# A change to a kernel

A Trainium2 kernel in raw Bass. Each change is traced through the code before it is run; then its result is given, and at the end why.

## The inputs

The reference program's inputs, by name, type and shape:

~~~text
x: float32 [64, 256, 256]
ctx_768: float32 [64, 120, 192]
L0_xattn_Wq: float32 [256, 256]
L0_xattn_Wk: float32 [192, 256]
L0_xattn_Wv: float32 [192, 256]
L0_xattn_Wo: float32 [256, 256]
L0_xattn_bo: float32 [256]
L0_ffn_ln1_g: float32 [256]
L0_ffn_ln1_b: float32 [256]
L0_ffn_w1: float32 [1024, 256]
L0_ffn_b1: float32 [1024]
L0_ffn_ln2_g: float32 [1024]
L0_ffn_ln2_b: float32 [1024]
L0_ffn_w2: float32 [256, 1024]
L0_ffn_b2: float32 [256]
~~~

## The kernel

This version passes the check below. Parts that the changes do not touch are left out, as marked.

~~~python
from contextlib import ExitStack
import numpy as np
import concourse.bass as bass
from concourse import mybir
P = 128
ALU = mybir.AluOpType
ACT = mybir.ActivationFunctionType
AX = mybir.AxisListType
F32 = mybir.dt.float32
F16 = mybir.dt.float16
BF16 = mybir.dt.bfloat16
HEADS = 8
# ... lines 13 to 15 left out
MAGIC = 12582912.0
HALF_ONE = 1536.0
MAGIC_H = MAGIC + float(0x6600)
def live(b, n):
    return not isinstance(b, int) or 0 <= b < n
# ... lines 21 to 23 left out
def steps(eng, first, last, skew_first, skew_last, body, unroll=2, aside={}):
# ... lines 25 to 32 left out
    for i in range(skew_last, last):
# ... lines 34 to 36 left out
def xattn_ffn(nc, KV, x, x_t, ctx_t_in, wq, wk, wv, wo, bo, ln1_g, ln1_b, w1, b1, ln2_g, ln2_b, w2, b2, out):
    NB, ROWS, D = x.shape
    KP = ctx_t_in.shape[3]
    F = w1.shape[2]
    T = ROWS // P
    C = D // P
    FC = F // P
    HD = D // HEADS
# ... lines 45 to 48 left out
    NBIAS = 6
# ... lines 50 to 52 left out
    with ExitStack() as ctx:
# ... lines 54 to 57 left out
        banks = ctx.enter_context(nc.psum_tensor("banks", [P, 8, 512], F32))
        bank = [banks[:, n, :] for n in range(4)]
# ... lines 60 to 62 left out
        ident_b = sb("ident_b", [P, P], BF16)
        ones = sb("ones", [P, P])
# ... lines 65 to 69 left out
        wq_c = sb("wq_c", [P, C, D])
        wo_sb = sb("wo_sb", [P, C, D])
        w_kv = sb("w_kv", [P, 3, D])
        bo_bc = sb("bo_bc", [P, D])
        neg_half = sb("neg_half", [P, 2 * T])
        w1_t = sb("w1_t", [P, C, F], BF16)
        w2_t = sb("w2_t", [P, FC, D], BF16)
# ... lines 77 to 79 left out
        g1_bc = sb("g1_bc", [P, D])
        b1n_bc = sb("b1n_bc", [P, D])
        b2_bc = sb("b2_bc", [P, D])
        eps_t = sb("eps_t", [P, T])
        inv_d3 = sb("inv_d3", [P, T])
        hq = sb("hq", [P, 4, T, D], BF16)
# ... lines 86 to 121 left out
        xr_loaded = [sem(f"xr_loaded{r}") for r in range(4)]
        x1_stored = [sem(f"x1_stored{r}") for r in range(4)]
# ... lines 124 to 129 left out
        kvq_ps = sem("kvq_ps")
# ... lines 131 to 142 left out
        log_done = sem("log_done")
        inv_done = sem("inv_done")
        on_done = sem("on_done")
        y_ps = sem("y_ps")
        xr_done = sem("xr_done")
# ... lines 148 to 156 left out
        h_affine = sem("h_affine")
# ... lines 158 to 161 left out
        hq_done = sem("hq_done")
        hq_cast = sem("hq_cast")
        turned = [sem(f"turned{r}") for r in range(4)]
        y_p = bank[0].rearrange("p (t n) -> p t n", t=T)
        sum_p = bank[0].rearrange("p (c n) -> p c n", c=C)
        o_p = bank[1].rearrange("p (c n) -> p c n", c=C)
        r_first_p = bank[0][:, 0:ROWS]
        r_next_p = bank[1][:, 0:ROWS]
        nmt_first_p = bank[0][:, ROWS:ROWS + P // 2].bitcast(F16)
        nmt_second_p = bank[0][:, 0:P // 2].bitcast(F16)
        nmt_p = bank[3][:, 0:P // 2].bitcast(F16)
        proj = banks[:, 2:4, :]
        k_p = bank[2][:, 0:C * KP].rearrange("p (c n) -> p c n", c=C)
        v_p = bank[3][0:KV, 0:D]
# ... lines 176 to 179 left out
        w2s_p = bank[3][:, 0:D]
# ... lines 181 to 188 left out
        o_t = sb("o_t", [P, 2, C, ROWS])
        xr = sb("xr", [P, 4, T, D])
        h = sb("h", [P, 4, T, D])
        f_st = sb("f_st", [P, 2, T, 6])
        f_mv = sb("f_mv", [P, 2, T, 2])
# ... lines 194 to 202 left out
        w2_sum = sb("w2_sum", [P, D], BF16)
# ... lines 204 to 218 left out
        gains_loaded = sem("gains_loaded")
# ... lines 220 to 237 left out
        part_centred = sem("part_centred")
        part_done = sem("part_done")
# ... lines 240 to 262 left out
        x_in = sb("x_in", [P, 2, T, D], scope=early_mem)
        xt = sb("xt", [P, 2, C, ROWS], scope=early_mem)
        x_sq = sb("x_sq", [P, 2, T, D], BF16, scope=early_mem)
        x1_sq = sb("x1_sq", [P, 2, T, D], BF16, scope=early_mem)
# ... lines 267 to 269 left out
        w2_raw = sb("w2_raw", [P, FC, D], scope=early_mem)
        b1_cols = sb("b1_cols", [P, F // P], scope=early_mem)
        b1_part = sb("b1_part", [P, 3, F // P], BF16, scope=early_mem)
        wq_sb = sb("wq_sb", [P, C, D], scope=early_mem)
# ... lines 274 to 276 left out
        g2_bc = sb("g2_bc", [P, F], scope=ffn_mem)
# ... lines 278 to 286 left out
        v_sb = sb("v_sb", [KV, 4, D], scope=late_mem)
# ... lines 288 to 291 left out
        g_t = sb("g_t", [P, 4, T, FC, P], F16, scope=ffn_mem)
# ... lines 293 to 299 left out
        late_res = hq[:, 0:2, :, :].rearrange("p r t n -> p (r t n)").bitcast(F32).rearrange("p (t n) -> p t n", t=T)
        b2n_p = banks[:, 0:T, :].rearrange("p t n -> p (t n)")
        y2_tiles = [bank[2][:, 0:D], bank[3][:, 0:D]]
        y2_first = [bank[0][:, 0:D], bank[1][:, 0:D]]
# ... lines 304 to 311 left out
        def left(b):
            return min(b, NB) if isinstance(b, int) else b
        with nc.Block() as block:
            @block.sync
            def _(sp):
                def load_rows():
                    for dst, src in ((g1_bc, ln1_g), (b1n_bc, ln1_b), (b2_bc, b2)):
                        sp.dma_start(dst[:, :], src.rearrange("(a n) -> a n", a=1).to_broadcast([P, D])).then_inc(rows_load, 16)
# ... lines 320 to 335 left out
                def load_last():
                    sp.dma_start(wo_sb[:, :, :], wo.rearrange("(c p) n -> p c n", p=P)).then_inc(s_load, 16)
                    sp.dma_start(bo_bc[:, :], bo.rearrange("(a n) -> a n", a=1).to_broadcast([P, D])).then_inc(s_load, 16)
                def load_gains():
                    sp.wait_ge(x_ssq, NB * T)
                    for dst, src in ((g2_bc, ln2_g), (b2n_bc, ln2_b)):
                        sp.wait_ge(kvq_ps, NB)
                        sp.dma_start(dst[:, :], src.rearrange("(a n) -> a n", a=1).to_broadcast([P, F])).then_inc(gains_loaded, 16)
# ... lines 344 to 361 left out
                def turn_rows(b, r):
                    sp.wait_ge(hq_cast, b + 1)
                    sp.dma_start(h_t[:, b, :, :], hq[:, r, :, :].rearrange("p t n -> p (t n)"), transpose=True).then_inc(turned[r], 16)
# ... lines 365 to 373 left out
                def attn(i, n):
# ... lines 375 to 392 left out
                        store_r(b, q)
                    if live(b, NB) and not (isinstance(i, int) and i <= -2):
                        load_turned(b, q)
                    b, r = i - 1, (n + 3) % 4
                    if live(b, NB):
# ... lines 398 to 404 stand in the diff
                sp.wait_ge(bias_load, 16 * HC)
                def ffn(j, n):
                    b, p = j - 2, n % 2
                    after(sp, y2_ps, (b - 3) * T)
                    for t in range(T):
                        sp.wait_ge(gq_done, b * T + t + 1)
                        sp.dma_start(g_t[:, b % 4, t, :, :], nq[:, p, t, :], transpose=True).then_inc(g_turned[p][t], 16)
                    if n % 2 == 0 and live(j + 4, NB):
                        turn_bias(j + 4, n // 2)
# ... lines 414 to 417 left out
                steps(sp, 2, NB - 1, FFN_L0, NB - 4, ffn, 4, {FFN_L0 - 1: scales_split})
                def store_last(b, t, count):
                    sp.wait_ge(last_out, count)
                    sp.dma_start(out[b].rearrange("(p t) n -> p t n", p=P)[:, t, :], xr[:, b % 4, t, :]).then_inc(last_stored, 16)
                for n, b in enumerate((NB - 2, NB - 1)):
                    for t in range(T):
                        store_last(b, t, n * T + t + 1)
                sp.wait_ge(last_stored, 16 * (2 * T + 2))
                for r in range(4):
                    sp.wait_ge(x1_stored[r], NB * 4)
                for r in range(4):
                    sp.wait_ge(stored[r], NB * 4 - 16)
            @block.gpsimd
            def _(pool):
                for n, m in enumerate((ident_h, ident_b)):
                    pool.memset(m[:, :], 0.0).then_inc(s_id, 1)
                    pool.wait_ge(s_id, 2 * n + 1)
                    pool.affine_select(out=m[:, :], in_=m[:, :], compare_op=ALU.not_equal, fill=1.0,
                                       base=0, pattern=[[-1, P]], channel_multiplier=1).then_inc(s_id, 1)
                for m, value in ((neg_half, -0.5), (eps_t, LN_EPS), (inv_d3, 1.0 / D ** 3),
                                 (var_mul, (1.0 + LN_EPS) / D), (var_add, LN_EPS * LN_EPS)):
# ... lines 439 to 453 left out
                def round_weight(n):
                    m, raw = weight_part(n)
                    pool.wait_ge(mean_done, 2)
                    pool.wait_ge(h_affine, W_STEP + 12 + 2 * n)
                    pool.tensor_scalar(raw, raw, w_inv[:, m:m + 1], MAGIC, ALU.mult, ALU.add).then_inc(w_rounded, 1)
                def clamp_weight(n):
                    m, raw = weight_part(n)
                    pool.wait_ge(w_rounded, n + 1)
                    pool.wait_ge(h_affine, W_STEP + 13 + 2 * n)
                    pool.tensor_scalar(raw, raw, MAGIC + 1.0, MAGIC - 1.0, ALU.min, ALU.max).then_inc(w_clamped, 1)
                weight_steps = {W_STEP + 14 + 2 * n: (lambda n=n: round_weight(n)) for n in range(4)}
                weight_steps.update({W_STEP + 15 + 2 * n: (lambda n=n: clamp_weight(n)) for n in range(4)})
                def split_scales(m):
# ... lines 467 to 469 left out
                    pool.wait_ge(h_affine, NB - 8 + 2 * m)
# ... lines 471 to 477 left out
                def split_rest(m):
# ... lines 479 to 481 left out
                    pool.wait_ge(h_affine, NB - 7 + 2 * m)
# ... lines 483 to 491 left out
                def add_bo(b, r):
                    pool.wait_ge(xr_loaded[r], (b - r) * 4 + 16)
                    pool.tensor_tensor(xr[:, r, :, :], xr[:, r, :, :], bo_bc[:, :].unsqueeze(1).to_broadcast([P, T, D]),
                                       ALU.add).then_inc(xr_done, 1)
                def add_b2(b, r):
                    pool.wait_ge(h_centred, b + 1)
                    pool.tensor_tensor(xr[:, r, :, :], xr[:, r, :, :], b2_bc[:, :].unsqueeze(1).to_broadcast([P, T, D]),
                                       ALU.add).then_inc(b2_done, 1)
                def quantise(b, r):
                    q = r % 2
                    pool.wait_ge(h_scaled, b + 1)
                    pool.tensor_copy(h_dq[:, b, :], h_cl[:, q, :])
                    for t in range(T):
# ... lines 505 to 510 stand in the diff
                    pool.tensor_tensor(f_ve[:, m, :], f_ssq[:, m, :], var_mul[:, :], ALU.mult).then_inc(f_ve_done, 1)
                    pool.wait_ge(f_ve_done, 2 * b + 1)
                    pool.tensor_tensor(f_ve[:, m, :], f_ve[:, m, :], var_add[:, :], ALU.add).then_inc(f_ve_done, 1)
                    pool.wait_ge(f_ve_done, 2 * b + 2)
                    pool.tensor_tensor(f_r[:, m, :], f_ve[:, m, :], neg_half[:, 0:T], ALU.pow).then_inc(f_r_done, 1)
                def attn(i, n):
# ... lines 517 to 521 left out
                    if live(b, NB):
# ... lines 523 to 525 left out
                        pool.tensor_tensor(x_ve[:, p, :], x_var[:, p, :], eps_t[:, :], ALU.add).then_inc(r_chain, 1)
                        pool.wait_ge(r_chain, b * 2 + 2)
                        after(pool, r_stored[p], (b - p) * 8 - 16 * (1 - p))
                        if isinstance(b, int) and b == 2:
                            pool.wait_ge(r_spread, 1)
                        pool.tensor_tensor(x_r[:, p, :], x_ve[:, p, :], neg_half[:, 0:T], ALU.pow).then_inc(r_done, 1)
                    if isinstance(i, int) and i in weight_steps:
# ... lines 533 to 541 stand in the diff
                    if live(b, NB - 4):
                        add_b2(b, (n + 1) % 4)
                    b = i - 1
                    if live(b, NB - 2):
                        add_bo(b, (n + 3) % 4)
                def store(b, r):
                    pool.wait_ge(out_done, b * T + T)
                    pool.dma_start(out[b].rearrange("(p t) n -> p t n", p=P), res[:, r, :, :],
                                   accum_op=ALU.add).then_inc(stored[r], 16)
# ... lines 551 to 553 left out
                def quantise_rows(t, r, scale):
                    p = r % 2
                    pool.tensor_scalar(nq[:, p, t, :], gn[r][:, t, :], scale, HALF_ONE,
                                       ALU.mult, ALU.add).then_inc(gq_done, 1)
# ... lines 558 to 566 left out
                def gain_part(b, t, n):
                    pool.wait_ge(part_centred, b * T + t + 1)
                    pool.tensor_tensor(gn[n][:, t, F - PART:F], part[:, n % 2, t, :],
                                       g2_bc[:, F - PART:F], ALU.mult).then_inc(part_done, 1)
# ... lines 571 to 581 left out
                def last_ffn():
# ... lines 583 to 587 left out
                    gain_part(NB - 1, 0, 3)
                    pool.wait_ge(g_affine, (NB - 2) * T)
                    first_scales(NB - 1)
                    gain_part(NB - 1, 1, 3)
# ... lines 592 to 602 left out
                def ffn(j, n):
                    gain_part(j, 0, n)
                    b = j - 6
                    if live(b, NB):
                        store(b, (n + 2) % 4)
                    scales(j, n % 2)
                    gain_part(j, 1, n)
                    quantise_batch(j - 2, (n + 2) % 4)
                def scale_last(m):
# ... lines 612 to 614 left out
                    pool.tensor_tensor(f_ve[:, m, :], f_ve[:, m, :], var_add[:, :], ALU.add).then_inc(f_ve_done, 1)
                    pool.wait_ge(f_ve_done, 2 * (NB - 2) + 2)
                    pool.wait_ge(h_affine, NB - 2)
                    pool.tensor_tensor(f_r[:, m, :], f_ve[:, m, :], neg_half[:, 0:T], ALU.pow).then_inc(f_r_done, 1)
                def power(b, m):
                    pool.wait_ge(h_affine, b - 1)
                    pool.wait_ge(last_ve, 1)
# ... lines 622 to 642 stand in the diff
                scales(2, 0)
                gain_part(2, 1, 2)
                quantise_batch(0, 0)
                ffn(3, 3)
                late = slice(SPLIT[2], SPLIT[3])
                pool.wait_ge(hq_done, SPLIT[3])
                pool.tensor_scalar(h_dq[:, late, :], h_dq[:, late, :], w_mean[:, 0:1], None, ALU.mult).then_inc(scale_done, 1)
# ... lines 650 to 656 stand in the diff
                store(NB - 5, 3)
            @block.vector
            def _(dve):
                dve.memset(ones[:, :], 1.0).then_inc(ones_set, 1)
                dve.memset(neg_one[:, :], -HALF_ONE).then_inc(s_const, 1)
                dve.memset(nm_part[:, :, :], 0.0).then_inc(s_sel, 1)
                dve.wait_ge(s_map, 2)
                dve.tensor_reduce(head_row[:, :], head_map[:, :, :, :], AX.XY, ALU.add).then_inc(s_head, 1)
                dve.tensor_reduce(block_row[:, :], head_map[:, :, :, :].rearrange("p c j b -> p b c j"), AX.XY, ALU.add).then_inc(s_head, 1)
# ... lines 666 to 671 left out
                for c in range(C):
                    dve.scalar_tensor_tensor(out=wq_c[:, c, :], in0=bank[1][:, 0:D], scalar=-1.0 / D, in1=wq_sb[:, c, :],
                                             op0=ALU.mult, op1=ALU.add).then_inc(wq_centred, 1)
# ... lines 675 to 688 left out
                def mean_magnitude():
                    dve.wait_ge(mag_sum, 1)
                    dve.tensor_reduce(w_total[:, :], bank[0][:, 0:8].rearrange("p (m n) -> p m n", m=2), AX.X, ALU.add).then_inc(total_done, 1)
                    dve.wait_ge(total_done, 1)
                    dve.tensor_scalar(w_mean[:, :], w_total[:, :], 1.0 / (F * D), CLIP, ALU.mult, ALU.max).then_inc(mean_done, 1)
# ... lines 694 to 709 left out
                aside = {2: rows_here}
                pieces = {NB - 7: lambda: invert_scales(0), NB - 6: lambda: invert_scales(1)}
                pieces.update({W_STEP + 4 + n: (lambda n=n: split_bias(n)) for n in range(4)})
                def largest(b):
                    after(dve, nmt_ps, b)
                    dve.wait_ge(raw_ps, b + 1)
# ... lines 716 to 722 stand in the diff
                    dve.wait_ge(nmt_ps, b + 1)
                    dve.tensor_reduce(nm_row[:, :], turned_maxima.rearrange("p (k r) -> p r k", r=32), AX.X, ALU.min).then_inc(min_done, 1)
                    after(dve, sc_ps, b)
                    dve.wait_ge(min_done, b + 1)
                    dve.tensor_tensor(nm_t[:, :, :], nm_row[:, :].unsqueeze(1).to_broadcast([P, RB, 32]),
                                      block_sel[:, :].unsqueeze(2).to_broadcast([P, RB, 32]), ALU.mult).then_inc(nmt_done, 1)
                def weigh(b, p):
                    after(dve, y_ps, b - 1)
                    dve.wait_ge(o_ps, b + 1)
                    dve.wait_ge(inv_done, b + 1)
                    dve.tensor_tensor(o_t[:, p, :, :], o_p, inv_sum[:, :, :], ALU.mult).then_inc(on_done, 1)
                def attn(i, n):
# ... lines 735 to 751 left out
                    if live(b, NB):
                        after(dve, hq_cast, b - 3)
                        dve.wait_ge(x1_ssq, b * T + T)
                        for t in range(T):
                            last = dve.scalar_tensor_tensor(out=h[:, r1, t, :], in0=xr[:, r1, t, :],
                                                            scalar=f_mean[:, q, t:t + 1], in1=g1_bc[:, :],
                                                            op0=ALU.subtract, op1=ALU.mult)
                        last.then_inc(h_centred, 1)
                        dve.wait_ge(f_r_done, b + 1)
                        dve.wait_ge(h_centred, b + 1)
                        for t in range(T):
                            last = dve.scalar_tensor_tensor(out=h[:, r1, t, :], in0=h[:, r1, t, :],
                                                            scalar=f_r[:, q, t:t + 1], in1=b1n_bc[:, :],
                                                            op0=ALU.mult, op1=ALU.add)
                        last.then_inc(h_affine, 1)
                        if isinstance(i, int) and i == NB - 1:
                            add_y(NB - 3, r2)
                        dve.wait_ge(h_affine, b + 1)
                        dve.tensor_reduce(h_max[:, q, :], h[:, r1, :, :], AX.X, ALU.max,
                                          apply_absolute_value=True).then_inc(h_maxed, 1)
                        after(dve, hq_done, b - 1)
# ... lines 773 to 794 left out
                def centre(j, t, n):
                    dve.wait_ge(part_centred, j * T + t + 1)
                    if t == 0:
                        after(dve, gq_done, (j - 3) * T)
                    dve.scalar_tensor_tensor(out=gn[n][:, t, 0:F - PART], in0=u_p[t][:, 0:F - PART], scalar=g_nm[:, n % 2, t:t + 1],
                                             in1=g2_bc[:, 0:F - PART], op0=ALU.add, op1=ALU.mult).then_inc(g_centred, 1)
                    if isinstance(j, int) and j < 4 and t == 0:
                        dve.memset(gn_floor[n], CLIP).then_inc(floor_set, 1)
                def affine_tile(j, t, n):
                    p = n % 2
                    if isinstance(j, int) and j == 0 and t == 0:
                        dve.wait_ge(b_placed, 1)
                    if t == 0:
                        dve.wait_ge(gr_done, j + 1)
                    dve.wait_ge(part_done, j * T + t + 1)
                    dve.wait_ge(g_centred, j * T + t + 1)
                    dve.scalar_tensor_tensor(out=gn[n][:, t, :], in0=gn[n][:, t, :], scalar=g_rq[:, p, t:t + 1],
                                             in1=b2n_p, op0=ALU.mult, op1=ALU.add).then_inc(g_affine, 1)
                def affine(j, n):
                    for t in range(T):
                        affine_tile(j, t, n)
                def largest_rows(j, n):
                    if isinstance(j, int) and j < 4:
                        dve.wait_ge(floor_set, j + 1)
                    after(dve, gdq_done, j - 3)
                    dve.wait_ge(g_affine, j * T + T)
                    dve.tensor_reduce(g_max[:, n, :], gn_floored[n], AX.X, ALU.max,
                                      apply_absolute_value=True).then_inc(g_maxed, 1)
                def ffn(j, n):
                    centre(j, 0, n)
                    affine(j - 1, (n + 3) % 4)
                    centre(j, 1, n)
                    largest_rows(j - 1, (n + 3) % 4)
                def statistics(b, r):
                    p = r % 2
                    dve.wait_ge(x1_done, b + 1)
                    for t in range(T):
                        last = dve.bn_stats(f_st[:, p, t, :], xr[:, r, t, :])
                    last.then_inc(x1_stats, 1)
                    dve.wait_ge(x1_stats, 1)
                    for t in range(T):
                        last = dve.bn_aggr(f_mv[:, p, t, :], f_st[:, p, t, :])
                    last.then_inc(x1_aggr, 1)
                    dve.wait_ge(x1_aggr, 1)
                    dve.tensor_scalar(f_ve[:, p, :], f_mv[:, p, :, 1], 1.0 + LN_EPS, LN_EPS * LN_EPS,
                                      ALU.mult, ALU.add).then_inc(last_ve, 1)
                def centre_h(b, r, mean):
                    p = r % 2
                    dve.wait_ge(hq_cast, b - 3)
                    for t in range(T):
                        last = dve.scalar_tensor_tensor(out=h[:, r, t, :], in0=xr[:, r, t, :],
                                                        scalar=mean[t], in1=g1_bc[:, :],
                                                        op0=ALU.subtract, op1=ALU.mult)
                    last.then_inc(h_centred, 1)
                def affine_h(b, r, between=None):
# ... lines 850 to 852 left out
                    for t in range(T):
                        last = dve.scalar_tensor_tensor(out=h[:, r, t, :], in0=h[:, r, t, :],
                                                        scalar=f_r[:, p, t:t + 1], in1=b1n_bc[:, :],
                                                        op0=ALU.mult, op1=ALU.add)
                    last.then_inc(h_affine, 1)
                    if between:
                        between()
                    dve.wait_ge(h_affine, b + 1)
                    dve.tensor_reduce(h_max[:, p, :], h[:, r, :, :], AX.X, ALU.max,
                                      apply_absolute_value=True).then_inc(h_maxed, 1)
                    dve.wait_ge(hq_done, b - 1)
# ... lines 864 to 868 left out
                steps(dve, A0, NB, L0, L1, attn, 4, aside)
                dve.wait_ge(x1_ssq, (NB - 2) * T)
                centre_h(NB - 3, 1, [f_mean[:, 1, t:t + 1] for t in range(T)])
                weigh(NB - 1, 1)
                affine_h(NB - 3, 1)
                add_y(NB - 2, 2)
# ... lines 875 to 887 stand in the diff
                steps(dve, 4, NB, FFN_L0, FFN_L1, ffn, 4, {4: lambda: invert_scales(2)})
                dve.wait_ge(gdq_done, NB - 4)
                for t in range(T):
                    affine_tile(NB - 1, t, 3)
                    dve.wait_ge(g_affine, (NB - 1) * T + t + 1)
                    dve.tensor_reduce(g_max[:, 3, t:t + 1], gn_floored[3][:, t, :], AX.X, ALU.max,
# ... lines 894 to 900 left out
                dve.tensor_scalar(nq[:, 1, 1, :], gn[3][:, 1, :], last_scale[:, 1:2], HALF_ONE, ALU.mult, ALU.add).then_inc(last_quant, 1)
                def add_residual(b, t, r, y):
                    dve.scalar_tensor_tensor(out=xr[:, r, t, :], in0=y[t], scalar=g_dq[:, r, t:t + 1],
                                             in1=xr[:, r, t, :], op0=ALU.mult, op1=ALU.add).then_inc(last_out, 1)
                dve.wait_ge(gdq_done, NB - 1)
                dve.wait_ge(out_done, (NB - 4) * T)
# ... lines 907 to 921 stand in the diff
            @block.scalar
            def _(act):
                act.preload_act_table_set("natural_log_exp_and_others")
                act.dma_start(wq_sb[:, :, :], wq.rearrange("(c p) n -> p c n", p=P)).then_inc(wq_load, 16)
                act.dma_start(w_kv[:, 0, :], wk[0:P, :]).then_inc(kv_load, 16)
# ... lines 927 to 929 left out
                def place_weight(n):
                    m, part = n // 4, n % 4
                    raw, wt = ((w1_raw, w1_t), (w2_raw, w2_t))[m]
                    cols = slice(part * C * F // 4, (part + 1) * C * F // 4)
                    act.wait_ge(w_clamped, n // 2 + 1)
                    act.activation(wt[:, :, :].rearrange("p a n -> p (a n)")[:, cols],
                                   raw[:, :, :].rearrange("p a n -> p (a n)")[:, cols], ACT.Copy, bias=-MAGIC).then_inc(tern_done, 1)
                def magnitude(n):
                    m, part = n // 4, n % 4
                    raw, wt = ((w1_raw, w1_t), (w2_raw, w2_t))[m]
# ... lines 940 to 945 left out
                def scale_rows(n):
                    v = slice(SPLIT[n], SPLIT[n + 1])
                    act.wait_ge(mean_done, 1)
                    act.wait_ge(hq_done, SPLIT[n + 1])
# ... lines 950 to 952 left out
                def cast_rows(b, r):
                    act.wait_ge(hq_done, b + 1)
                    after(act, turned[r], (b - r) * 4)
                    act.activation(hq[:, r, :, :], h[:, r, :, :], ACT.Copy, bias=-MAGIC).then_inc(hq_cast, 1)
                def row_statistics(b, p, r):
# ... lines 958 to 960 left out
                    for t in range(T):
                        act.activation(x1_sq[:, p, t, :], xr[:, r, t, :], ACT.Copy, scale=1.0 / D,
# ... lines 963 to 967 left out
                def last_statistics(p, r):
# ... lines 969 to 971 left out
                    for t in range(T):
                        act.activation(g_dev[:, t, 0:D], xr[:, r, t, :], ACT.Copy, scale=1.0 / D,
                                       accum_out=f_mean[:, p, t:t + 1]).then_inc(x1_summed, 1)
                    for t in range(T):
                        act.wait_ge(x1_summed, (NB - 2) * T + t + 1)
                        act.activation(g_dev[:, t, 0:D], xr[:, r, t, :], ACT.Square, scale=-1.0,
                                       bias=f_mean[:, p, t:t + 1], accum_out=f_ssq[:, p, t:t + 1]).then_inc(x1_ssq, 1)
                def logarithms(b):
                    act.wait_ge(sum_ps, b + 1)
                    act.activation(log_sum[:, :, :], sum_p, ACT.Ln).then_inc(log_done, 1)
                def inverses(b):
                    after(act, on_done, b)
                    act.wait_ge(log_done, b + 1)
# ... lines 985 to 1006 left out
                def attn(i, n):
# ... lines 1008 to 1020 left out
                    if live(i - 4, NB):
                        cast_rows(i - 4, n % 4)
                    b = i + 4
                    if live(b, NB):
# ... lines 1025 to 1029 left out
                        for t in range(T):
                            act.wait_ge(x_summed, b * T + t + 1)
                            act.activation(x_sq[:, p, t, :], x_in[:, p, t, :], ACT.Square, scale=-float(D),
# ... lines 1033 to 1068 left out
                def ffn(j, n):
                    p = n % 2
                    b = j - 5
                    gelu(j, 0, p)
                    if live(b, NB):
                        residual(b, 1, (n + 3) % 4)
                    deviation(j, 0, p)
                    gelu(j, 1, p)
                    if live(b + 1, NB):
                        residual(b + 1, 0, n)
                    deviation(j, 1, p)
                    if live(j - 2, NB):
                        step_size(j - 2, (n + 2) % 4)
                    variance(j, p)
# ... lines 1083 to 1085 left out
                aside[NB - 2] = copy_weight_sum
                steps(act, A0, NB, L0, L1, attn, 4, aside)
                logarithms(NB - 1)
                inverses(NB - 1)
                act.activation(table[:, :], ones[:, 0:1], ACT.Gelu)
                act.wait_ge(x1_ssq, (NB - 2) * T)
# ... lines 1092 to 1099 stand in the diff
                ffn(3, 3)
                def late_quantise(b, t, p, r):
                    act.wait_ge(late_inv, b - NB + 4)
                    act.wait_ge(g_turned[p][t], 8 * (b - p))
                    act.activation(nq[:, p, t, :], gn[r][:, t, :], ACT.Copy, scale=g_rq[:, p, T + t:T + t + 1],
                                   bias=HALF_ONE).then_inc(late_quant, 1)
                def late_residual(b, t):
                    act.wait_ge(gdq_done, b + 1)
                    act.wait_ge(y2_ps, b * T + t + 1)
                    for r in range(2):
                        act.wait_ge(turned[r], NB * 4)
# ... lines 1111 to 1134 left out
                steps(act, 4, NB - 1, FFN_L0, FFN_L1, ffn, 4)
# ... lines 1136 to 1140 left out
            def _(pe):
# ... lines 1142 to 1145 left out
                for n in range(WARM):
                    pe.matmul(bank[2][:, 0:P], ones[:, :], ones[:, :], start=True, stop=True)
                pe.wait_ge(wq_load, 16)
                for c in range(C):
                    last = pe.matmul(bank[1][:, 0:D], ones[:, :], wq_sb[:, c, :], start=(c == 0), stop=(c == C - 1))
                last.then_inc(wq_sum, 1)
# ... lines 1152 to 1159 left out
                def sum_magnitudes():
                    pe.wait_ge(mag_done, 8)
                    pe.wait_ge(x1_done, W_STEP + 11)
                    pe.matmul(bank[0][:, 0:8], ones[:, :], w_abs[:, :, :].rearrange("p m n -> p (m n)"),
                              start=True, stop=True).then_inc(mag_sum, 1)
                def sum_weights():
# ... lines 1166 to 1169 left out
                    for f in range(FC):
                        last = pe.matmul(w2s_p, ident_b[:, :], w2_t[:, f, :], start=(f == 0), stop=(f == FC - 1))
                    last.then_inc(w2s_ps, 1)
                    unused_products()
                aside = {-3: other_constants, -2: row_maps, 1: last_loads}
                def rows_up(b, t, n):
                    if t == 0:
                        if n % 2 == 0:
                            pe.wait_ge(bias_turned, b * 8 + 16)
                        if isinstance(b, int) and b <= FFN_L0:
                            pe.wait_ge(turned[n], 16 * (b // 4) + 16)
                    pe.wait_ge(g_centred, (b - 1) * T + t + 1)
                    pe.wait_ge(ssq_done, (b - 1) * T + t + 1)
                    for m in range(F // 512):
                        cols = slice(m * 512, (m + 1) * 512)
                        for c in range(C):
                            pe.matmul(u_p[t][:, cols], h_t[:, b, t * C + c, :], w1_t[:, c, cols],
                                      start=(c == 0), stop=False, skip_group_check=True)
                    k = 32 * (T * (n % 2) + t)
                    for m in range(F // 512):
                        cols = slice(m * 512, (m + 1) * 512)
                        last = pe.matmul(u_p[t][:, cols], bias_st[k:k + NBIAS, n // 2, :],
                                         bias_mov[k:k + NBIAS, cols], start=False, stop=True, skip_group_check=True)
                    last.then_inc(u_ps, 1)
                def first_rows_up(t):
                    for m in range(F // 512):
                        cols = slice(m * 512, (m + 1) * 512)
                        for c in range(C):
                            pe.matmul(u_p[t][:, cols], h_t[:, 0, t * C + c, :], w1_t[:, c, cols],
                                      start=(c == 0), stop=False, skip_group_check=True)
                    for m in range(F // 512):
                        cols = slice(m * 512, (m + 1) * 512)
                        last = pe.matmul(u_p[t][:, cols], bias_st[32 * t:32 * t + NBIAS, 0, :],
                                         bias_mov[32 * t:32 * t + NBIAS, cols], start=False, stop=True, skip_group_check=True)
# ... lines 1204 to 1210 stand in the diff
                                            nq[:, b % 2, t, f * P:(f + 1) * P], ident_h[:, :])
                    last.then_inc(gt_ps, 1)
                def tile_down(b, t, r, y):
                    for f in range(FC):
                        pe.matmul(y, g_t[:, r, t, f, :], w2_t[:, f, :],
                                  start=(f == 0), stop=False, skip_group_check=True)
                    return pe.matmul(y, neg_one[:, :], w2_sum[:, :], start=False, stop=True, skip_group_check=True)
# ... lines 1218 to 1223 left out
                def spread_offset():
                    pe.wait_ge(gains_loaded, 32)
                    pe.wait_ge(on_done, NB)
                    pe.wait_ge(x1_done, NB)
                    for t in range(T):
                        last = pe.matmul(bank[t][:, :], ones[0:1, :], b2n_bc[0:1, t * 512:(t + 1) * 512],
                                         start=True, stop=True, skip_group_check=True)
                    last.then_inc(b_placed, 1)
                def ffn(j, n):
                    if live(j + 1, NB):
                        rows_up(j + 1, 0, (n + 1) % 4)
                    if live(j - 4, NB):
                        rows_down(j - 4, 1, n)
# ... lines 1237 to 1249 stand in the diff
                    pe.wait_ge(k_done, b + 1)
                    for c in range(C):
                        for j in range(HC):
                            last = pe.matmul(sc_p[:, j, c, :], k_t[strip(j), p, c, :], q_t[strip(j), p, c, :],
                                             start=(c == 0), stop=False, skip_group_check=True)
                    last.then_inc(raw_ps, 1)
# ... lines 1256 to 1258 left out
                def turn_second_minima():
                    pe.wait_ge(log_done, 1)
                    pe.wait_ge(max_done, 2)
                    pe.transpose(nmt_second_p, nm_part[:, :, :].rearrange("p j n -> p (j n)"), ident_h[:, :]).then_inc(nmt_ps, 1)
                def spread_first_scales(b):
# ... lines 1264 to 1269 left out
                    pe.matmul(r_next_p if b else r_first_p, ones[:, :], r_diag[:, :, :].rearrange("p n t -> p (n t)"),
                              start=True, stop=True).then_inc(r_spread_ps, 1)
                def turn_minima(b):
                    pe.wait_ge(q_done, left(b + 2))
                    pe.wait_ge(v_done, left(b + 2))
                    pe.wait_ge(max_done, b + 1)
                    pe.transpose(nmt_p, nm_part[:, :, :].rearrange("p j n -> p (j n)"), ident_h[:, :]).then_inc(nmt_ps, 1)
                def shift(b):
                    pe.wait_ge(nmt_done, b + 1)
                    for c in range(C):
                        for j in range(HC):
                            last = pe.matmul(sc_p[:, j, c, :], head_sel[strip(j), c, :],
                                             nm_t[strip(j), :, :].rearrange("p b r -> p (b r)"),
                                             start=False, stop=(c == C - 1), skip_group_check=True)
                    last.then_inc(sc_ps, 1)
                def values(b, r):
                    after(pe, on_done, b)
                    pe.wait_ge(v_done, b + 1)
                    for c in range(C):
                        for j in range(HC):
                            h_ = HC * c + j
                            last = pe.matmul(o_p[strip(j), c, :], v_sb[:, r, h_ * HD:(h_ + 1) * HD],
                                             probs[:, r % 2, j, c, :], start=True, stop=True, skip_group_check=True)
                    last.then_inc(o_ps, 1)
                def sums(b, p):
# ... lines 1295 to 1298 left out
                    for c in range(C):
                        for j in range(HC):
                            last = pe.matmul(sum_p[strip(j), c, :], ones[0:KV, 0:HD], probs[:, p, j, c, :],
                                             start=True, stop=True, skip_group_check=True)
                    last.then_inc(sum_ps, 1)
# ... lines 1304 to 1310 left out
                def keys(b, p):
                    after(pe, k_done, b)
                    pe.matmul(k_p[:, 0, :], w_kv[low, 2, 0:P], ctx_t[low, p, 1, :],
                              start=True, stop=False, skip_group_check=True)
                    pe.matmul(v_p, ctx_t[high, p, 1, 0:KV], w_kv[high, 2, :], start=False, stop=True)
                    pe.matmul(k_p[:, 1, :], w_kv[low, 2, P:D], ctx_t[low, p, 1, :],
                              start=False, stop=False, skip_group_check=True)
                    for m in range(C):
                        pe.matmul(k_p[:, m, :], w_kv[:, 0, m * P:(m + 1) * P], ctx_t[:, p, 0, :],
                                  start=False, stop=(m == C - 1), skip_group_check=True)
                def query_part(b, m, p):
# ... lines 1322 to 1325 left out
                    for c in range(C):
                        last = pe.matmul(q_p[:, m, :], wq_c[:, c, m * P:(m + 1) * P],
                                         xt[:, p, c, :], start=(c == 0), stop=(c == C - 1))
                    if m == C - 1:
                        last.then_inc(kvq_ps, 1)
# ... lines 1331 to 1333 left out
                def project_tile(b, t, p):
                    if t == 0:
                        pe.wait_ge(log_done, left(b + 2))
                        pe.wait_ge(on_done, b + 1)
                    for c in range(C):
                        last = pe.matmul(y_p[:, t, :], o_t[:, p, c, t * P:(t + 1) * P],
# ... lines 1340 to 1348 stand in the diff
                        for m in range(FILL):
                            pe.matmul(bank[1][:, 0:P], ones[:, :], ones[:, :], start=True, stop=True)
                        scores(0, 0)
                        spread_first_scales(1)
                    elif live(i, NB) and not (isinstance(i, int) and i == 0):
                        scores(i, p)
# ... lines 1355 to 1359 left out
                    if live(i - 2, NB):
                        project_tile(i - 2, 0, p)
                    if isinstance(i, int) and i == NB - 1:
                        unused_products(2)
                    if live(i, NB) and not (isinstance(i, int) and i <= 1):
                        turn_minima(i)
                    if isinstance(i, int) and i == NB - 1:
                        unused_products(6)
                    if live(i - 2, NB) and not (isinstance(i, int) and i == NB - 1):
                        project_tile(i - 2, 1, p)
# ... lines 1370 to 1375 left out
                    if live(i + 2, NB):
# ... lines 1377 to 1381 left out
                        if isinstance(i, int) and i == -1:
# ... lines 1383 to 1387 left out
                            for m in range(FILL):
                                pe.matmul(bank[0][:, 0:P], ones[:, :], ones[:, :], start=True, stop=True)
# ... lines 1390 to 1395 left out
                    if isinstance(i, int) and i == NB - 1:
                        project_tile(i - 2, 1, p)
                        unused_products(2)
                    if isinstance(i, int) and i == NB - 1:
                        pe.wait_ge(bias_load, 16 * HC)
                        pe.wait_ge(bias_turned, 16)
                        pe.wait_ge(turned[0], 16)
                        pe.wait_ge(probs_done, 4 * i + 2)
                        first_rows_up(0)
                steps(pe, A0, NB, L0, L1, attn, 4, aside)
# ... lines 1406 to 1417 stand in the diff
                ffn(3, 3)
                def all_rows():
                    for r in range(4):
                        pe.wait_ge(turned[r], NB * 4)
                steps(pe, 4, NB, FFN_L0, FFN_L1, ffn, 4, {FFN_L0 - 1: all_rows})
# ... lines 1423 to 1453 left out
INS = ["x", "x_t", "ctx_t", "L0_xattn_Wq", "L0_xattn_Wk", "L0_xattn_Wv", "L0_xattn_Wo", "L0_xattn_bo",
       "L0_ffn_ln1_g", "L0_ffn_ln1_b", "w1_t", "L0_ffn_b1", "L0_ffn_ln2_g", "L0_ffn_ln2_b",
       "w2_t", "L0_ffn_b2"]
def laid_out(inputs):
# ... lines 1458 to 1461 left out
    turned = a["ctx_768"].transpose(0, 2, 1)
    turned = np.concatenate([turned, turned[:, :, :P - turned.shape[2]]], axis=2)
    rest = turned[:, P:, :]
    a["ctx_t"] = np.stack([turned[:, :P, :], np.concatenate([rest, rest], axis=1)], axis=2)
    for name, w in (("w1_t", a["L0_ffn_w1"]), ("w2_t", a["L0_ffn_w2"])):
# ... lines 1467 to 1483 left out
~~~

## The check

Each version is built for the chip and then run in the instruction-level simulator with its race detector on. The run must end, and the outputs must be finite and agree with the reference within bounds. A version can fail by a data race, a semaphore race, a deadlock, NaN or inf, wrong values, a read of memory that it has not written, or a refusal by the build. The simulator fills memory that was never written with NaN and refuses most reads of bytes that still belong to an earlier tile.

## Change 1, to the kernel above

~~~diff
--- before.py
+++ after.py
@@ -398,7 +398,7 @@
                         after(sp, x1_stored[r], (b - r) * 4)
                         sp.dma_start(xr[:, r, :, :], x[b].rearrange("(p t) n -> p t n", p=P)).then_inc(xr_loaded[r], 16)
                     b, r = i - 4, n
-                    if live(b, NB):
+                    if live(b, NB - 4):
                         sp.wait_ge(b2_done, b + 1)
                         sp.dma_start(out[b].rearrange("(p t) n -> p t n", p=P), xr[:, r, :, :]).then_inc(x1_stored[r], 16)
                 steps(sp, A0, NB + 5, L0, L1, attn, 4, aside)
@@ -505,6 +505,11 @@
                         last = pool.tensor_scalar(h[:, r, t, :], h[:, r, t, :], h_qs[:, q, t:t + 1], MAGIC,
                                                   ALU.mult, ALU.add)
                     last.then_inc(hq_done, 1)
+                def cast_rows(b, r):
+                    pool.wait_ge(hq_cast, b)
+                    pool.wait_ge(hq_done, b + 1)
+                    pool.wait_ge(turned[r], (b - r) * 4)
+                    pool.tensor_scalar(hq[:, r, :, :], h[:, r, :, :], -MAGIC, None, ALU.add).then_inc(hq_cast, 1)
                 def scale_rows(b, m):
                     after(pool, h_affine, b - 1)
                     pool.wait_ge(x1_ssq, b * T + T)
@@ -533,9 +538,6 @@
                         weight_steps[i]()
                     if isinstance(i, int) and i in split_steps:
                         split_steps[i]()
-                    if isinstance(i, int) and i == NB - 1:
-                        pool.wait_ge(h_affine, NB - 3)
-                        add_bo(NB - 2, 2)
                     b = i - 3
                     if live(b, NB):
                         quantise(b, (n + 1) % 4)
@@ -622,21 +624,21 @@
                     pool.tensor_tensor(f_r[:, m % 2, :], f_ve[:, m % 2, :], neg_half[:, 0:T], ALU.pow).then_inc(f_r_done, 1)
                 steps(pool, A0, NB, L0, L1, attn, 4, aside)
                 scale_rows(NB - 3, 1)
-                pool.wait_ge(h_affine, NB - 2)
-                add_bo(NB - 1, 3)
+                cast_rows(NB - 4, 0)
                 quantise(NB - 3, 1)
+                cast_rows(NB - 3, 1)
+                power(NB - 2, 2)
                 gain_part(0, 0, 0)
-                power(NB - 2, 2)
-                add_b2(NB - 4, 0)
                 gain_part(0, 1, 0)
                 first_scales(0)
                 scale_last(1)
                 quantise(NB - 2, 2)
+                add_b2(NB - 4, 0)
+                gain_part(1, 0, 1)
                 add_b2(NB - 3, 1)
-                gain_part(1, 0, 1)
+                add_b2(NB - 2, 2)
                 gain_part(1, 1, 1)
                 first_scales(1)
-                add_b2(NB - 2, 2)
                 gain_part(2, 0, 2)
                 quantise(NB - 1, 3)
                 add_b2(NB - 1, 3)
@@ -650,7 +652,7 @@
                 def first_parts_stored():
                     split_rest(2)
                     for r in range(4):
-                        pool.wait_ge(x1_stored[r], NB * 4)
+                        pool.wait_ge(x1_stored[r], (NB - 4) * 4)
                 steps(pool, 4, NB - 1, FFN_L0, FFN_L1, ffn, 4, {4: lambda: split_scales(2), 5: first_parts_stored})
                 last_ffn()
                 store(NB - 6, 2)
@@ -716,7 +718,10 @@
                     dve.tensor_reduce(nm_part[:, :, 0:C * RB], blocks_p, AX.X, ALU.max, negate=True,
                                       apply_transpose=True).then_inc(max_done, 1)
                 def add_y(b, r):
-                    dve.wait_ge(xr_done, b + 1)
+                    if isinstance(b, int) and b >= NB - 2:
+                        dve.wait_ge(xr_loaded[r], (b - r) * 4 + 16)
+                    else:
+                        dve.wait_ge(xr_done, b + 1)
                     dve.wait_ge(y_ps, b + 1)
                     dve.tensor_tensor(xr[:, r, :, :], y_p, xr[:, r, :, :], ALU.add).then_inc(x1_done, 1)
                 def smallest(b, turned_maxima):
@@ -875,13 +880,17 @@
                 statistics(NB - 2, 2)
                 dve.wait_ge(gains_loaded, 32)
                 centre(0, 0, 0)
+                centre_h(NB - 2, 2, [f_mv[:, 0, t, 0:1] for t in range(T)])
                 add_y(NB - 1, 3)
-                centre_h(NB - 2, 2, [f_mv[:, 0, t, 0:1] for t in range(T)])
                 centre(0, 1, 0)
                 affine_h(NB - 2, 2)
                 dve.wait_ge(x1_ssq, (NB - 2) * T + T)
                 centre_h(NB - 1, 3, [f_mean[:, 1, t:t + 1] for t in range(T)])
-                ffn(1, 1)
+                affine_tile(0, 0, 0)
+                centre(1, 0, 1)
+                affine_tile(0, 1, 0)
+                centre(1, 1, 1)
+                largest_rows(0, 0)
                 affine_h(NB - 1, 3)
                 ffn(2, 2)
                 ffn(3, 3)
@@ -907,15 +916,12 @@
                 dve.tensor_scalar(g_dq[:, 3, :], g_max[:, 3, :], w_out[:, 0:1], None, ALU.mult).then_inc(gdq_done, 1)
                 dve.wait_ge(b2_done, NB)
                 for b, r, part_ in ((NB - 4, 0, res[:, 0, :, :]), (NB - 3, 1, late_res)):
-                    dve.wait_ge(x1_stored[r], NB * 4)
                     dve.wait_ge(out_done, b * T + T)
                     dve.tensor_tensor(xr[:, r, :, :], xr[:, r, :, :], part_, ALU.add).then_inc(late_sum, 1)
-                dve.wait_ge(x1_stored[2], NB * 4)
                 dve.wait_ge(gdq_done, NB)
                 for t in range(T):
                     dve.wait_ge(y2_ps, (NB - 2) * T + t + 1)
                     add_residual(NB - 2, t, 2, y2_tiles)
-                dve.wait_ge(x1_stored[3], NB * 4)
                 for t in range(T):
                     dve.wait_ge(last_y, t + 1)
                     add_residual(NB - 1, t, 3, y2_first)
@@ -1092,8 +1098,7 @@
                 ffn(0, 0)
                 last_statistics(1, 3)
                 ffn(1, 1)
-                cast_rows(NB - 4, 0)
-                cast_rows(NB - 3, 1)
+                act.wait_ge(hq_cast, NB - 2)
                 cast_rows(NB - 2, 2)
                 ffn(2, 2)
                 cast_rows(NB - 1, 3)
@@ -1204,7 +1209,7 @@
                     last.then_inc(u_ps, 1)
                 def unused_products(count=FC):
                     for f in range(count):
-                        pe.matmul(bank[2][:, 0:D], ident_b[:, :], w2_t[:, f, :], start=True, stop=True, skip_group_check=True)
+                        pe.matmul(bank[2][:, 0:D], ident_b[:, :], w2_t[:, f % FC, :], start=True, stop=True, skip_group_check=True)
                 def turn_gelus(b, t):
                     for f in range(FC):
                         last = pe.transpose(late_gt[b][:, t, :].bitcast(F16).rearrange("p (f n) -> p f n", n=P)[:, f, :],
@@ -1237,13 +1242,13 @@
                     elif j == 0:
                         spread_offset()
                     else:
-                        unused_products()
+                        unused_products(8)
                     if live(j + 1, NB):
                         rows_up(j + 1, 1, (n + 1) % 4)
                     if live(j - 3, NB - 4):
                         rows_down(j - 3, 0, (n + 1) % 4)
                     elif isinstance(j, int) and j < 3:
-                        unused_products()
+                        unused_products((14, 20, 8)[j])
                 def scores(b, p):
                     after(pe, probs_done, 4 * b)
                     pe.wait_ge(q_done, b + 1)
@@ -1340,9 +1345,16 @@
                                          wo_sb[:, c, :], start=(c == 0), stop=(c == C - 1))
                     if t == T - 1:
                         last.then_inc(y_ps, 1)
-                def project(b, p):
-                    for t in range(T):
-                        project_tile(b, t, p)
+                def project_biased(b, p):
+                    pe.wait_ge(log_done, left(b + 2))
+                    for t in range(T):
+                        pe.matmul(y_p[:, t, :], ones[0:1, :], bo_bc[0:1, :], start=(t == 0), stop=False, skip_group_check=True)
+                    pe.wait_ge(on_done, b + 1)
+                    for t in range(T):
+                        for c in range(C):
+                            last = pe.matmul(y_p[:, t, :], o_t[:, p, c, t * P:(t + 1) * P],
+                                             wo_sb[:, c, :], start=False, stop=(c == C - 1), skip_group_check=True)
+                    last.then_inc(y_ps, 1)
                 def attn(i, n):
                     p, q = n % 2, 1 - n % 2
                     if isinstance(i, int) and i == -1:
@@ -1406,12 +1418,11 @@
                 pe.wait_ge(probs_done, 4 * NB)
                 sums(NB - 1, 1)
                 values(NB - 1, 3)
+                project_biased(NB - 2, 0)
                 first_rows_up(1)
-                project(NB - 2, 0)
-                unused_products(6)
+                unused_products(3)
                 pe.wait_ge(x1_done, NB - 1)
-                project(NB - 1, 1)
-                unused_products(3)
+                project_biased(NB - 1, 1)
                 ffn(0, 0)
                 ffn(1, 1)
                 ffn(2, 2)
~~~

### Trace

1. The diff in order.
 - sp attn: the x1 store to `out[b]` is limited to b < NB-4. It touches `xr`, `out`, `x1_stored[r]`.
 - pool: a new `cast_rows` writes `hq[:, r]` from `h[:, r]` and increments `hq_cast`.
 - pool attn at i == NB-1: `add_bo(NB - 2, 2)` is removed.
 - pool tail: `add_bo(NB-1,3)` and a wait on `h_affine` NB-2 are removed. Casts of NB-4 and NB-3 are added, and power, gain_part and add_b2 are reordered.
 - pool `first_parts_stored`: the bound becomes (NB-4)*4.
 - dve `add_y`: the last two batches wait on `xr_loaded[r]`.
 - dve tail: `centre_h(NB-2)` moves before `add_y(NB-1)`, and `ffn(1,1)` is opened up and reordered.
 - dve end: four `x1_stored` waits are removed.
 - act: two casts become a wait on `hq_cast` NB-2.
 - pe: filler counts change, `f % FC` is added, and `project_biased` adds `bo_bc` through the array.

2. Store counts. With NB a multiple of 4 (as `x1_stored[r]` reaching NB*4 = 16*NB/4 implies), ring r now gets NB/4 - 1 stores, so its semaphore ends at 4*NB - 16 = (NB-4)*4. The pool wait matches this. The sp block has, at its end, `for r in range(4): sp.wait_ge(x1_stored[r], NB * 4)`. Is that line altered? The diff's sp hunk covers only lines 398 to 404, and this line is printed after `store_last` in the kernel as unchanged. The question is whether anything else increments `x1_stored`.

3. The increments of `x1_stored[r]`. The printed one is in sp `attn`: `sp.dma_start(out[b]..., xr[:, r, :, :]).then_inc(x1_stored[r], 16)`, with b = i - 4. Before the change, b in 0..NB-1 gives NB/4 stores per r. For NB = 32 that is 8 stores, or 128 = NB*4, so the old total exactly met the sp tail wait with this one increment. After the change, b in 0..27 gives 7 stores, or 112. The tail wait still asks 128. The old pool wait in `first_parts_stored`, NB*4, was met early in the FFN, so no store late in the FFN was its source. The new pool wait asks 112, which agrees with a total of 112.

4. Could the final outputs supply the missing 16? `store_last` increments `last_stored`, and its wait is `16 * (2 * T + 2)`. That is 2T per-tile stores for NB-2 and NB-1 plus two more for NB-4 and NB-3, whose lines are left out near 414 to 417 or in the act part. `late_sum` feeds those. The pool accumulates into `out` with `stored[r]`, whose sp wait is NB*4-16: batches 0..NB-5 only. So none of these adds to `x1_stored`. In the old code the semaphore total would be beyond NB*4 if a hidden increment existed; the old waits of NB*4 on dve guarded rewriting `xr[:, r]` after the plain store, so the last plain store was the increment that reached NB*4. Every ring of the sp tail is therefore 16 short.

5. Does `live` drop the batches? `live(b, n)` returns true for a non-int b, otherwise 0 <= b < n. In the unrolled end i = NB..NB+3 gives b = NB-4..NB-1: false for all four. If the dynamic loop part ran to L1, its b is a register value and is always live, but the peeled part begins at `skew_last` and the loop must stop before NB-dependent guards such as b = i + 4 < NB. So loop i is below about NB-4, b below NB-8; none of the four is issued.

6. Are `out[NB-4..NB-1]` written anyway? Late batches are completed in `xr` and stored whole with plain DMAs, so dropping the first stores loses no data. Values do not depend on it, and the removed dve `x1_stored` waits guarded only against these stores.

7. Pool cast. `pool.tensor_scalar(hq, h, -MAGIC, None, ALU.add)` is SBUF to SBUF with a bf16 output, legal on GpSimd. h - MAGIC is exact for integers. `hq_cast` order: pool waits NB-4 before its first, then NB-3. Act casts NB-5 and before; `cast_rows(i-4)` at i = NB-1 is NB-5, so act reaches NB-4 and pool goes to NB-3 and NB-2; act waits NB-2. `turned[0]` at b = NB-4 asks (NB-4)*4, which is the NB/4 - 1 earlier turns. The order closes.

8. `late_res` overlays `hq[:, 0:2]`. Its writer must wait for turned rows 0 and 1; `late_residual` waits `turned[r]` NB*4 for r in 0 and 1. It closes.

9. `project_biased`. `ones[0:1, :]` is [1,128] fp32 and `bo_bc[0:1, :]` is [1, D]; K = 1, output [128, D]. D = 256 with T = 2 fits one bank of 512. `start=(t == 0)` clears the whole bank's bits, so t = 1 overwrites, and later matmuls accumulate. The Trainium skill's PSUM page states this rule. `bo_bc` was loaded through `s_load`, which the pe needed for `wo_sb`. For NB-2 the bias write into bank 0 follows `sums(NB-1)`, also in bank 0: `log_done` left(NB) = NB closes that read. For NB-1, `x1_done` NB-1 closes the y_p read.

10. Residual for the last two: `xr_loaded[r]` (b-r)*4+16 is the full count of that ring's loads. `b2_done` order NB-4..NB-1 is kept, and `add_b2(NB-2)` waits `h_centred` NB-1, which dve gives before `ffn(2,2)`. `gain_part(1,0,1)` before it needs `part_centred` from act's ffn(1,1), after `last_statistics`, fed by `add_y(NB-1)`; dve does this without waiting on pool's later work. No cycle is visible in the printed part.

11. Ranking. The removal of four stores against an unchanged sp wait of NB*4 on each of four semaphores is certain on every schedule: sp would hold at `x1_stored[0]` >= NB*4 with the value (NB-4)*4. The other places close or show only possible trouble. The forecast is that the run does not end because of that tail wait.

Verdict before the run: it deadlocks (chance of passing: 4 in 100).

### Result

The version failed with a data race.

~~~text
RaceCondition: Single-core race (core 0)
READ(g2_bc) without proper synchronization with prior op WRITE(g2_bc) that updates gains_loaded to 16, but this READ only waited on gains_loaded >= 0. The prior op is SDMA packets on HWDGE queue of SP (qSPDynamicHW) engines 0,1,2,3,4,5,6,7,8,9,10,11,12,13,14,15 (#518 on engine 0).
Prior Instruction I-884 :  SP DMACopy wait:S[kvq_ps]>=64 out=[dt.float32@g2_bc_set:[[1024, 128], [1, 1024]]] in=[dt.float32@in_L0_ffn_ln2_g_set:[[0, 128], [1, 1024]]] queue=qSPDynamicHW mode=Copy oob_is_err=True cce_op=AluOpType.bypass single_packet=False ant_dge_precooked=True  update:S[gains_loaded]+=16
Current Instruction I-2169 :  PL TensorTensor wait:S[part_centred]>=1 out=[dt.float32@gn_low_set+720:[[4112, 128], [1, 304]]] in=[dt.float32@part_set:[[1216, 128], [1, 304]], dt.float32@g2_bc_set+720:[[1024, 128], [1, 304]]] op=AluOpType.mult  update:S[part_done]++1
~~~

## Trying a fix

The current instruction, `gain_part(0, 0, 0)` on pool, reads `g2_bc` from column 720 after waiting only `part_centred` >= 1. The prior write is SP's first `load_gains` DMA, which waits `kvq_ps` >= 64 (so NB = 64) and raises `gains_loaded` by 16. DVE and PE wait for 32; pool has no printed wait. The change removed `add_bo(NB - 1, 3)`, whose `xr_loaded[3]` wait on a later SP load likely ordered pool indirectly. Pool needs both increments, 32, since 16 may mix two DMAs; one wait before its first gain product covers all later ones. The stores have the trace's slip (steps 2 to 4): each `x1_stored[r]` now ends at 15 * 16 = 240, while SP's tail wants 256. That wait becomes `(NB - 4) * 4`.

~~~diff
--- before.py
+++ after.py
@@ -425,5 +425,5 @@
                 sp.wait_ge(last_stored, 16 * (2 * T + 2))
                 for r in range(4):
-                    sp.wait_ge(x1_stored[r], NB * 4)
+                    sp.wait_ge(x1_stored[r], (NB - 4) * 4)
                 for r in range(4):
                     sp.wait_ge(stored[r], NB * 4 - 16)
@@ -629,4 +629,5 @@
                 cast_rows(NB - 3, 1)
                 power(NB - 2, 2)
+                pool.wait_ge(gains_loaded, 32)
                 gain_part(0, 0, 0)
                 gain_part(0, 1, 0)
~~~

Pool's first read of `g2_bc` now follows both gain loads, and their count of 32 is already required by DVE and PE, so the wait adds no visible cycle. The SP tail asks for exactly the 15 stores per slot. What may remain is another order lost with `add_bo`, or a missing wait for `bo_bc` on PE before `project_biased`, since that load's wait is left out. A pass is more likely than not. Chance of passing: 77 in 100.

The patched version passed the check.

The patched version passed, not run on a chip. The wait for `gains_loaded` 32 cures the race and keeps the change. Pool may hold at it where only `part_centred` held it before. The run tested both hunks together, so the tail edit to `(NB - 4) * 4` is not proven alone. The link from `xr_loaded[3]` to the gains was a guess at left-out lines. No other printed place needs mending.

## Why change 1 failed

A wait by Vector or the PE orders nothing on Pool unless Pool waits on something that follows it. Pool reads `g2_bc` in `gain_part(0, 0, 0)` after waiting only for `part_centred`. The change removed the last two of Pool's `xr_loaded` waits, in `add_bo(NB - 2, 2)` and `add_bo(NB - 1, 3)`; that one of them had ordered the gains is inferred, because the place where SP runs `load_gains` is left out. The removed `h_affine` waits could not help: both counts are met before Vector's own gains wait.

By the Trainium skill's DMA page, data has landed only at the full increment. A chip could therefore read stale gains if the load were late. How often is not run.

The trace in hindsight. No step asked who orders Pool's read of `g2_bc`. Step 10 followed `gain_part(1,0,1)` only for `part_centred` and cycles, and step 1 listed the removed `add_bo` without its `xr_loaded` wait. The printed code showed `dve.wait_ge(gains_loaded, 32)` and `pe.wait_ge(gains_loaded, 32)`, but no such wait on Pool in front of `gain_part(0, 0, 0)`, whose operand includes `g2_bc[:, F - PART:F]`.

Steps 2 to 4 hold on the SP tail, with NB = 64 in place of the 32 of the example. The patched version asks `(NB - 4) * 4` there. The hang itself is not run; the race was reported first.

Step 11 took a hang at the very end as met first, though a race earlier in the run stops the check sooner. Its sentence that the other places close or show only possible trouble was false, since the read of `g2_bc` was open. Step 9 took `bo_bc` as loaded from an `s_load` wait of the PE that is not printed.

To carry over. When a change removes an instruction together with its DMA wait, list every later read on that engine and check that each loaded operand is still ordered by a wait of that engine or a chain that includes the load. A hang at the tail ranks below an unordered read met earlier.
